# Completion waits between the GpSimd constant-building instructions in the setup block of a fused patch-embedding, attention and quantised-FFN kernel

A Trainium2 kernel in raw Bass, reviewed for correctness before it was run.

## The reference

~~~python
import numpy as np
import jax
import jax.numpy as jnp
def _softmax(x, axis=-1):
    return jax.nn.softmax(x, axis=axis)
def _gelu(x):
    return jax.nn.gelu(x, approximate=True)
def _silu(x):
    return jax.nn.silu(x)
def _sigmoid(x):
    return jax.nn.sigmoid(x)
def _layernorm(x, axis=-1, eps=1e-05):
    m = jnp.mean(x, axis=axis, keepdims=True)
    v = jnp.var(x, axis=axis, keepdims=True)
    return (x - m) / jnp.sqrt(v + eps)
def _scatter_add(tgt, idx, src, axis=0):
    return tgt.at[idx].add(src)
def _segment_sum(src, seg, n):
    return jax.ops.segment_sum(src, seg, n)
kernel_name = 'mk_early_fusion_d1_tok_img1024_r4_52950c'
def setup_inputs(seed: int=0):
    np.random.seed(seed)
    _w = jnp.asarray
    def _rec_inputs():
        import jax
        import jax.numpy as jnp
        _rk = jax.random.key(seed)
        x = -0.000222058 + 0.999998 * jax.random.normal(jax.random.fold_in(_rk, 1), (128, 3, 64, 64), jnp.float32)
        txt = 0.000354947 + 1.41246 * jax.random.normal(jax.random.fold_in(_rk, 2), (128, 32, 256), jnp.float32)
        return (x, txt)
    x, txt = _rec_inputs()
    def _L0_tok_setup():
        import jax, jax.numpy as jnp
        import numpy as np
        IMG, PS, C, OUT = (64, 16, 3, 256)
        NP = IMG // PS
        IN_FEAT = C * PS * PS
        key = jax.random.key(seed)
        k1, k2, k3, k4 = jax.random.split(key, 4)
        x = jax.random.normal(k1, (128, C, IMG, IMG), dtype=jnp.float32)
        W = jax.random.normal(k2, (OUT, IN_FEAT), dtype=jnp.float32) / np.sqrt(IN_FEAT)
        b = jax.random.normal(k3, (OUT,), dtype=jnp.float32) * 0.01
        pos_emb = jax.random.normal(k4, (NP * NP, OUT), dtype=jnp.float32)
        return {'x': x, 'W': W, 'b': b, 'pos_emb': pos_emb}
    _L0_tok_all = _L0_tok_setup()
    _L0_tok_in = {k: v for k, v in _L0_tok_all.items() if k in ('W', 'b', 'pos_emb')}
    del _L0_tok_all
    def _L0_attn_setup():
        import jax, jax.numpy as jnp
        import numpy as np
        B, S, E = (4, 512, 256)
        HIDDEN = 256
        HEADS = 16
        key = jax.random.key(seed)
        k0, k1, k2, k3, k4 = jax.random.split(key, 5)
        inputs = jax.random.normal(k0, (B, S, E), dtype=jnp.float32)
        W_qkv = jax.random.normal(k1, (E, 3 * HIDDEN), dtype=jnp.float32) * 0.02
        b_qkv = jnp.zeros((3 * HIDDEN,), dtype=jnp.float32)
        W_out = jax.random.normal(k2, (HIDDEN, HIDDEN), dtype=jnp.float32) * 0.02
        b_out = jnp.zeros((HIDDEN,), dtype=jnp.float32)
        return {'inputs': inputs, 'W_qkv': W_qkv, 'b_qkv': b_qkv, 'W_out': W_out, 'b_out': b_out}
    _L0_attn_all = _L0_attn_setup()
    _L0_attn_in = {k: v for k, v in _L0_attn_all.items() if k in ('W_qkv', 'b_qkv', 'W_out', 'b_out')}
    del _L0_attn_all
    def _L0_ffn_setup():
        import jax, jax.numpy as jnp
        import numpy as np
        LN_EPS = 0.001
        EPS = 1e-05
        QB = 128.0
        def ste_round(x):
            return x + jax.lax.stop_gradient(jnp.round(x) - x)
        key = jax.random.key(seed)
        k1, k2 = jax.random.split(key)
        x = jax.random.normal(k1, (4, 2048, 256), dtype=jnp.float32)
        weight = jax.random.normal(k2, (256, 256), dtype=jnp.float32) * 0.02
        ln_gamma = jnp.ones((256,), dtype=jnp.float32)
        ln_beta = jnp.zeros((256,), dtype=jnp.float32)
        return {'x': x, 'weight': weight, 'ln_gamma': ln_gamma, 'ln_beta': ln_beta}
    _L0_ffn_all = _L0_ffn_setup()
    _L0_ffn_in = {k: v for k, v in _L0_ffn_all.items() if k in ('weight', 'ln_gamma', 'ln_beta')}
    del _L0_ffn_all
    return {'x': x, 'txt': txt, 'L0_tok_W': _L0_tok_in['W'], 'L0_tok_b': _L0_tok_in['b'], 'L0_tok_pos_emb': _L0_tok_in['pos_emb'], 'L0_attn_W_qkv': _L0_attn_in['W_qkv'], 'L0_attn_b_qkv': _L0_attn_in['b_qkv'], 'L0_attn_W_out': _L0_attn_in['W_out'], 'L0_attn_b_out': _L0_attn_in['b_out'], 'L0_ffn_weight': _L0_ffn_in['weight'], 'L0_ffn_ln_gamma': _L0_ffn_in['ln_gamma'], 'L0_ffn_ln_beta': _L0_ffn_in['ln_beta']}
def reference(x, txt, L0_tok_W, L0_tok_b, L0_tok_pos_emb, L0_attn_W_qkv, L0_attn_b_qkv, L0_attn_W_out, L0_attn_b_out, L0_ffn_weight, L0_ffn_ln_gamma, L0_ffn_ln_beta):
    import jax
    import jax.numpy as jnp
    def _L0_tok_ref(x, W, b, pos_emb):
        import jax, jax.numpy as jnp
        import numpy as np
        IMG, PS, C, OUT = (64, 16, 3, 256)
        NP = IMG // PS
        IN_FEAT = C * PS * PS
        B = x.shape[0]
        p = x.reshape(B, C, NP, PS, NP, PS).transpose(0, 1, 2, 4, 3, 5)
        p = p.transpose(0, 2, 3, 1, 4, 5)
        p = p.reshape(B, NP * NP, IN_FEAT)
        out = jnp.einsum('bnf,of->bno', p, W) + b + pos_emb
        return out
    def _L0_attn_ref(inputs, W_qkv, b_qkv, W_out, b_out):
        import jax, jax.numpy as jnp
        import numpy as np
        B, S, E = (4, 512, 256)
        HIDDEN = 256
        HEADS = 16
        Bv, Sv, Ev = inputs.shape
        x = inputs @ W_qkv + b_qkv
        x = x.reshape(Bv, HEADS, Sv, -1)
        q, k, v = jnp.split(x, 3, axis=-1)
        scale = (2 * HIDDEN) ** (-0.5)
        qk = jnp.einsum('bhse,bhte->bhst', q, k) * scale
        mask = jnp.triu(jnp.full((Sv, Sv), -jnp.inf, dtype=qk.dtype), k=1)
        attn = jax.nn.softmax(qk + mask, axis=-1)
        sa = jnp.einsum('bhst,bhte->bhse', attn, v).reshape(Bv, Sv, -1)
        return sa @ W_out + b_out
    def _L0_ffn_ref(x, weight, ln_gamma, ln_beta):
        import jax, jax.numpy as jnp
        import numpy as np
        LN_EPS = 0.001
        EPS = 1e-05
        QB = 128.0
        def ste_round(x):
            return x + jax.lax.stop_gradient(jnp.round(x) - x)
        mu = jnp.mean(x, axis=-1, keepdims=True)
        var = jnp.var(x, axis=-1, keepdims=True)
        xn = (x - mu) * jax.lax.rsqrt(var + LN_EPS) * ln_gamma + ln_beta
        beta = jnp.mean(jnp.abs(weight))
        w_q = jnp.clip(ste_round(weight / (beta + EPS)), -1.0, 1.0)
        gamma = jnp.max(jnp.abs(xn))
        xq = jnp.clip(xn * QB / gamma, -QB + EPS, QB - EPS)
        y = jnp.einsum('bsd,du->bsu', xq, w_q)
        return y * (gamma * beta / QB)
    h = _L0_tok_ref(x, L0_tok_W, L0_tok_b, L0_tok_pos_emb)
    h = jnp.concatenate([h, txt], axis=1)
    h = h + _L0_attn_ref(_layernorm(h, axis=-1), L0_attn_W_qkv, L0_attn_b_qkv, L0_attn_W_out, L0_attn_b_out)
    h = h + _L0_ffn_ref(_layernorm(h, axis=-1), L0_ffn_weight, L0_ffn_ln_gamma, L0_ffn_ln_beta)
    return h
_drawn_inputs = setup_inputs
def setup_inputs(seed=0):
    import zlib
    import numpy as np
    out = dict(_drawn_inputs(seed))
    spreads = {'L0_attn_b_qkv': (0.0, 0.8),
     'L0_attn_b_out': (0.0, 0.1),
     'L0_ffn_ln_gamma': (1.0, 0.535),
     'L0_ffn_ln_beta': (0.0, 0.564)}
    factors = {'L0_tok_b': 8.0}
    for name, (base, spread) in spreads.items():
        noise = np.random.default_rng([zlib.crc32(name.encode()), seed]).standard_normal(out[name].shape)
        drawn = base * np.exp(spread * noise) if base else spread * noise
        out[name] = jnp.asarray(drawn.astype(out[name].dtype))
    for name, factor in factors.items():
        out[name] = (out[name] * factor).astype(out[name].dtype)
    return out
~~~

## The kernel before

This version failed with a data race:

~~~text
RaceCondition: Serialization hazard (Pool instruction with Q7 core 4 reading SBUF partitions 64-79 then Pool instruction with Q7 core 0 reading SBUF partitions 64-79): the earlier instruction is Pool instruction #8 and engine Pool is only synchronized with Pool instructions through #6 when the current instruction issues; two Q7 cores both reading, or both writing, the same 16 SBUF partitions at the same time can corrupt data and hang the Pool engine (seen on trn2 hardware). Make the Pool engine wait for the earlier instruction's completion before it issues the current one.
Earlier instruction:
I-69 :  PL TensorScalarAffineSelect out=[dt.float32@ident_set:[[128, 128], [1, 128]]] in=[R[Pool_val_1065353216_70], dt.float32@z2_set:[[768, 128], [1, 128]]] base=0 pattern=[[-1, 128]] channel_multiplier=1 compare_op=AluOpType.not_equal fill_value=nan  update:S[s_const]++1
Current instruction:
I-75 :  PL TensorScalarAffineSelect out=[dt.float32@mask_set+3072:[[48, 64], [1, 48]]] in=[R[Pool_val_-10374682_76], dt.float32@mask_set+3072:[[48, 64], [1, 48]]] base=0 pattern=[[-1, 48]] channel_multiplier=1 compare_op=AluOpType.is_ge fill_value=nan  update:S[s_const]++1
~~~

~~~python
from contextlib import ExitStack
import concourse.bass as bass
from concourse import mybir
F32 = mybir.dt.float32
ALU = mybir.AluOpType
ACT = mybir.ActivationFunctionType
AX = mybir.AxisListType
P = 128
ST = 16
R = 3
J = 16
D = 16
S = R * J
SP2 = 64
E = 256
QKV = 3 * E
KT = E // P
KX = 768 // P
UNITS = 8
SLOTS = 8
SCALE = float(2 * E) ** -0.5
MASKED = -3.0e38
LN_EPS = 1e-5
FFN_LN_EPS = 1e-3
QB = 128.0
CLIP = QB - 1e-5
def build(nc, x_patches, txt_whole, txt_part, tok_w, tok_b, pos, w_qkv, b_qkv, w_out, b_out, w_ffn,
          ln_gamma, ln_beta, out):
    with ExitStack() as ctx:
        def sb(name, shape, dt=F32):
            return ctx.enter_context(nc.sbuf_tensor(name, shape, dt))
        def sem(name):
            return ctx.enter_context(nc.semaphore(name))
        H = sb("H", [P, ST, R * E])
        XNT = sb("XNT", [P, ST, KT * R * P])
        wq_sb = sb("wq_sb", [P, KT, QKV])
        wo_sb = sb("wo_sb", [P, KT, E])
        wf_sb = sb("wf_sb", [P, KT, E])
        tw_sb = sb("tw_sb", [P, KX, E])
        bq_sb = sb("bq_sb", [P, QKV])
        bo_sb = sb("bo_sb", [P, E])
        posb = sb("posb", [P, E])
        gam = sb("gam", [P, KT])
        bet = sb("bet", [P, KT])
        mask = sb("mask", [P, S])
        ident = sb("ident", [P, P])
        half = sb("half", [P, R])
        pmax = sb("pmax", [P, ST])
        small = sb("small", [P, 16])
        xp = [sb(f"xp{i}", [P, KX, P]) for i in range(2)]
        emb = [sb(f"emb{i}", [P, E]) for i in range(2)]
        st1 = sb("st1", [P, R, 6])
        mv1 = sb("mv1", [P, R, 2])
        ve1 = sb("ve1", [P, R])
        rs1 = sb("rs1", [P, R])
        z1 = sb("z1", [P, R, E])
        hT = sb("hT", [P, KT, R * P])
        qkv = sb("qkv", [P, R, QKV])
        qT = [sb(f"qT{i}", [P, 32 * S + 16]) for i in range(2)]
        kT = [sb(f"kT{i}", [P, 32 * S + 16]) for i in range(2)]
        vT = [sb(f"vT{i}", [P, 64, D + 1]) for i in range(2)]
        Sm = [sb(f"Sm{i}", [P, SLOTS, S]) for i in range(2)]
        mx = [sb(f"mx{i}", [P, SLOTS]) for i in range(2)]
        Pr = [sb(f"Pr{i}", [P, SLOTS, SP2]) for i in range(4)]
        PT = [sb(f"PT{i}", [P, 4, P]) for i in range(2)]
        OT = sb("OT", [P, 32, S])
        O = sb("O", [P, S, 32])
        rc = sb("rc", [P, S])
        sa = sb("sa", [P, R, E])
        st2 = sb("st2", [P, R, 6])
        mv2 = sb("mv2", [P, R, 2])
        ve2 = sb("ve2", [P, 4, R])
        rs2 = sb("rs2", [P, R])
        z2 = sb("z2", [P, R, E])
        saT = z2[:].rearrange("p r e -> p (r e)").rearrange("p (k m) -> p k m", k=KT)
        zero = z2[:, 0, 0:P]
        psS = [ctx.enter_context(nc.psum_tensor(f"psS{i}", [P, SLOTS, SP2], F32)) for i in range(2)]
        psO = [ctx.enter_context(nc.psum_tensor(f"psO{i}", [P, 512], F32)) for i in range(2)]
        psP = ctx.enter_context(nc.psum_tensor("psP", [P, 4, P], F32))
        psA = [ctx.enter_context(nc.psum_tensor(f"psA{i}", [P, 512], F32)) for i in range(2)]
        psC = ctx.enter_context(nc.psum_tensor("psC", [P, 512], F32))
        w_in = sem("w_in")
        s_zero, s_const, s_prep, s_pool0 = sem("s_zero"), sem("s_const"), sem("s_prep"), sem("s_pool0")
        ld_x = [sem(f"ld_x{i}") for i in range(2)]
        ld_t = [sem(f"ld_t{i}") for i in range(2)]
        ld_e = [sem(f"ld_e{i}") for i in range(2)]
        e_mm, e_ev = sem("e_mm"), sem("e_ev")
        bn1, av1, pw1, r1, zz1 = sem("bn1"), sem("av1"), sem("pw1"), sem("r1"), sem("zz1")
        h_mm, h_ev = sem("h_mm"), sem("h_ev")
        q_mm, q_ev, qk_t = sem("q_mm"), sem("q_ev"), sem("qk_t")
        v_mm, v_ev = sem("v_mm"), sem("v_ev")
        s_mm, s_ev, s_max, s_sub, s_exp = sem("s_mm"), sem("s_ev"), sem("s_max"), sem("s_sub"), sem("s_exp")
        p_mm, p_ev, o_mm, o_ev = sem("p_mm"), sem("p_ev"), sem("o_mm"), sem("o_ev")
        o_t, o_rc, o_sa = sem("o_t"), sem("o_rc"), sem("o_sa")
        c_mm, c_ev, w_mm, w_ev, h_bias = sem("c_mm"), sem("c_ev"), sem("w_mm"), sem("w_ev"), sem("h_bias")
        bn2, av2, pw2, r2, zz2 = sem("bn2"), sem("av2"), sem("pw2"), sem("r2"), sem("zz2")
        t_mm, t_ev, a_max = sem("t_mm"), sem("t_ev"), sem("a_max")
        g_max, g_all, g_sc = sem("g_max"), sem("g_all"), sem("g_sc")
        x_sc, x_cl, y_mm, y_ev = sem("x_sc"), sem("x_cl"), sem("y_mm"), sem("y_ev")
        st_o = [sem(f"st_o{i}") for i in range(2)]
        def after(s, per, k):
            return s * per + k
        def alone(eng):
            eng.nop(nofuse=True)
        def A_bank(par, use):
            return psA[(par + use) % 2]
        def A_free(eng, s, use):
            if use < 2:
                if not (isinstance(s, int) and s == 0):
                    eng.wait_ge(v_ev, after(s - 1, 4, 3 + use))
            elif use == 2:
                eng.wait_ge(e_ev, after(s, 1, 1))
            elif use < 5:
                eng.wait_ge(h_ev, after(s, 2, use - 2))
            elif use < 11:
                eng.wait_ge(q_ev, after(s, 6, use - 4))
            else:
                eng.wait_ge(v_ev, after(s, 4, use - 10))
        def unit(s, par, n, prev, cur):
            if n >= 0:
                return (s, par, n) if cur else None
            return (s - 1, 1 - par, n + UNITS) if prev else None
        def half_count(s, n):
            return s * 2 + n // 4
        def pe_iteration(pe, s, par, prev, cur, nxt):
            for t in range(8):
                if cur:
                    c, hh = t % 4, t // 4
                    if t == 0:
                        pe.wait_ge(qk_t, after(s, 6, 6))
                    if t >= 2 or prev:
                        pe.wait_ge(s_ev, after(s, 8, t - 1))
                    alone(pe)
                    for slot in range(SLOTS):
                        for v in range(2):
                            g = 16 * hh + 2 * slot + v
                            mm = nc.tensor.matmul(psS[t % 2][64 * v:64 * v + 64, slot, 0:S],
                                                  qT[par][32 * c:32 * c + D, g * S:g * S + SP2],
                                                  kT[par][32 * c:32 * c + D, g * S:g * S + S],
                                                  start=True, stop=True)
                    mm.then_inc(s_mm, 1)
                if u := unit(s, par, t - 2, prev, cur):
                    us, up, un = u
                    pe.wait_ge(s_exp, after(us, 8, un + 1))
                    if un > 0 or not (isinstance(us, int) and us == 0):
                        pe.wait_ge(p_ev, after(us, 8, un))
                    for k in range(4):
                        mm = nc.tensor.transpose(psP[:, k, :], Pr[un % 4][:, 2 * k:2 * k + 2, :].rearrange("p a b -> p (a b)"),
                                                 ident[:])
                    mm.then_inc(p_mm, 1)
                if nxt:
                    pe_stage_a(pe, s + 1, 1 - par, t)
                if u := unit(s, par, t - 3, prev, cur):
                    us, up, un = u
                    c, hh = un % 4, un // 4
                    pe.wait_ge(p_ev, after(us, 8, un + 1))
                    if un == 0:
                        pe.wait_ge(v_ev, after(us, 4, 4))
                    if c == 0 and not (isinstance(us, int) and us == 0 and hh == 0):
                        pe.wait_ge(o_ev, half_count(us, un))
                    alone(pe)
                    for hu in range(2):
                        for kk in range(4):
                            for v in range(2):
                                g = c * 16 + (4 * hh + kk) * 2 + v
                                mm = nc.tensor.matmul(psO[hu][32 * c:32 * c + D + 1, (2 * kk + v) * S:(2 * kk + v + 1) * S],
                                                      vT[up][64 * hu:64 * hu + S, g, :],
                                                      PT[un % 2][64 * hu:64 * hu + S, kk, 64 * v:64 * v + S],
                                                      start=True, stop=True)
                    mm.then_inc(o_mm, 1)
                if prev:
                    pe_stage_c(pe, s - 1, t)
        def pe_stage_a(pe, s, par, t):
            if t == 0:
                pe.wait_ge(ld_x[par], half_of(s, par))
                A_free(pe, s, 0)
                for k in range(KX):
                    mm = nc.tensor.matmul(A_bank(par, 0)[:, 0:E], xp[par][:, k, :], tw_sb[:, k, :],
                                          start=(k == 0), stop=(k == KX - 1))
                mm.then_inc(e_mm, 1)
            if t == 3:
                pe.wait_ge(zz1, after(s, 3, 3))
                for k in range(KT):
                    A_free(pe, s, 1 + k)
                    for r in range(R):
                        mm = nc.tensor.transpose(A_bank(par, 1 + k)[:, r * P:(r + 1) * P], z1[:, r, k * P:(k + 1) * P],
                                                 ident[:])
                    mm.then_inc(h_mm, 1)
            if t in (4, 5, 6):
                r = t - 4
                pe.wait_ge(h_ev, after(s, 2, 2))
                for ch in range(2):
                    A_free(pe, s, 3 + 2 * r + ch)
                    for k in range(KT):
                        mm = nc.tensor.matmul(A_bank(par, 3 + 2 * r + ch)[:, 0:384], hT[:, k, r * P:(r + 1) * P],
                                              wq_sb[:, k, ch * 384:(ch + 1) * 384], start=(k == 0), stop=(k == KT - 1))
                    mm.then_inc(q_mm, 1)
            if t == 7:
                pe.wait_ge(q_ev, after(s, 6, 6))
                vcol = qkv[:].rearrange("p r (j c) -> p (r j) c", c=S)
                for q in range(4):
                    A_free(pe, s, 9 + q)
                    alone(pe)
                    for i in range(4):
                        e = 32 + 4 * q + i
                        mm = nc.tensor.transpose(A_bank(par, 9 + q)[0:S, i * P:(i + 1) * P], vcol[:, :, e], ident[:])
                    mm.then_inc(v_mm, 1)
        def half_of(s, par):
            return (s - par) * 8 + 16
        def pe_stage_c(pe, s, t):
            if t == 4:
                pe.wait_ge(o_sa, after(s, 1, 1))
                for k in range(KT):
                    if k > 0:
                        pe.wait_ge(c_ev, after(s, 2, 1))
                    elif not (isinstance(s, int) and s == 0):
                        pe.wait_ge(t_ev, after(s - 1, 2, 2))
                    for r in range(R):
                        mm = nc.tensor.transpose(psC[:, r * P:(r + 1) * P], sa[:, r, k * P:(k + 1) * P], ident[:])
                    mm.then_inc(c_mm, 1)
            if t == 5:
                pe.wait_ge(c_ev, after(s, 2, 2))
                for r in range(R):
                    if r > 0:
                        pe.wait_ge(w_ev, after(s, 3, r))
                    for k in range(KT):
                        mm = nc.tensor.matmul(psC[:, 0:E], saT[:, k, r * P:(r + 1) * P], wo_sb[:, k, :],
                                              start=(k == 0), stop=(k == KT - 1))
                    mm.then_inc(w_mm, 1)
            if t == 7:
                pe.wait_ge(zz2, after(s, 3, 3))
                for k in range(KT):
                    pe.wait_ge(*((w_ev, after(s, 3, 3)) if k == 0 else (t_ev, after(s, 2, 1))))
                    for r in range(R):
                        mm = nc.tensor.transpose(psC[:, r * P:(r + 1) * P], z2[:, r, k * P:(k + 1) * P], ident[:])
                    mm.then_inc(t_mm, 1)
        def act_iteration(act, s, par, prev, cur, nxt):
            for t in range(8):
                if u := unit(s, par, t - 2, prev, cur):
                    us, up, un = u
                    act.wait_ge(p_mm, after(us, 8, un + 1))
                    if un >= 2 or not (isinstance(us, int) and us == 0):
                        act.wait_ge(o_mm, after(us, 8, un - 1))
                    nc.scalar.activation(PT[un % 2][:], psP[:], ACT.Copy).then_inc(p_ev, 1)
                if nxt and t == 3:
                    if not (isinstance(s, int) and s == -1):
                        act.wait_ge(q_mm, after(s, 6, 6))
                    for k in range(KT):
                        act.wait_ge(h_mm, after(s + 1, 2, k + 1))
                        nc.scalar.activation(hT[:, k, :], A_bank(1 - par, 1 + k)[:, 0:R * P], ACT.Copy).then_inc(h_ev, 1)
                if nxt and t == 7:
                    if not (isinstance(s, int) and s < 1):
                        act.wait_ge(o_mm, after(s - 1, 8, 8))
                    for q in range(4):
                        act.wait_ge(v_mm, after(s + 1, 4, q + 1))
                        src = A_bank(1 - par, 9 + q)[0:S, :].rearrange("p (e g u v) -> p u g v e", e=4, u=2, v=2)
                        for hu in range(2):
                            dst = vT[1 - par][64 * hu:64 * hu + S, :, 4 * q:4 * q + 4].rearrange(
                                "p (g v) e -> p g v e", v=2)
                            a = nc.scalar.activation(dst, src[:, hu], ACT.Copy)
                        a.then_inc(v_ev, 1)
                if cur:
                    act.wait_ge(s_sub, after(s, 8, t + 1))
                    nc.scalar.activation(Pr[t % 4][:, :, 0:S], Pr[t % 4][:, :, 0:S], ACT.Exp).then_inc(s_exp, 1)
                if (u := unit(s, par, t - 3, prev, cur)) and u[2] % 4 == 3:
                    us, up, un = u
                    hh = un // 4
                    act.wait_ge(o_mm, after(us, 8, un + 1))
                    if hh == 0 and not (isinstance(us, int) and us == 0):
                        act.wait_ge(o_t, after(us - 1, 1, 1))
                    for hu in range(2):
                        dst = OT[:, 16 * hh:16 * hh + 16, :].rearrange("p (k u v) s -> p u k v s", u=2, v=2)[:, hu]
                        src = psO[hu][:, 0:8 * S].rearrange("p (k v s) -> p k v s", k=4, v=2)
                        a = nc.scalar.activation(dst, src, ACT.Copy)
                    a.then_inc(o_ev, 1)
                if prev and t == 4:
                    if not (isinstance(s, int) and s == 1):
                        act.wait_ge(t_mm, after(s - 2, 2, 2))
                    for k in range(KT):
                        act.wait_ge(c_mm, after(s - 1, 2, k + 1))
                        nc.scalar.activation(saT[:, k, :], psC[:, 0:R * P], ACT.Copy).then_inc(c_ev, 1)
                if prev and t == 7:
                    for k in range(KT):
                        act.wait_ge(t_mm, after(s - 1, 2, k + 1))
                        dst = XNT[:, bass.ds(s - 1, 1), k * R * P:(k + 1) * R * P]
                        nc.scalar.activation(dst, psC[:, 0:R * P].unsqueeze(1), ACT.Identity, bias=bet[:, k:k + 1],
                                             scale=gam[:, k:k + 1]).then_inc(t_ev, 1)
        def pool_iteration(pool, s, par, prev, cur, nxt):
            for t in range(8):
                if cur:
                    pool.wait_ge(s_max, after(s, 8, t + 1))
                    if t >= 4 or prev:
                        pool.wait_ge(p_mm, after(s, 8, t - 3))
                    nc.gpsimd.tensor_tensor(Pr[t % 4][:, :, 0:S], Sm[t % 2][:],
                                            mx[t % 2][:].unsqueeze(2).to_broadcast([P, SLOTS, S]),
                                            ALU.subtract).then_inc(s_sub, 1)
                if nxt and t == 2:
                    pool.wait_ge(av1, after(s + 1, 3, 3))
                    alone(pool)
                    nc.gpsimd.tensor_scalar(ve1[:], mv1[:, :, 1], LN_EPS, None, ALU.add).then_inc(pw1, 1)
                    pool.wait_ge(pw1, after(s + 1, 1, 1))
                    if not (isinstance(s, int) and s == -1):
                        pool.wait_ge(zz1, after(s, 3, 3))
                    nc.gpsimd.tensor_tensor(rs1[:], ve1[:], half[:], ALU.pow).then_inc(r1, 1)
                if prev and t == 6:
                    pool.wait_ge(av2, after(s - 1, 3, 3))
                    alone(pool)
                    v = mv2[:, :, 1]
                    steps = [
                        lambda: nc.gpsimd.tensor_scalar(ve2[:, 0, :], v, LN_EPS, None, ALU.add),
                        lambda: nc.gpsimd.tensor_tensor(ve2[:, 1, :], ve2[:, 0, :], half[:], ALU.pow),
                        lambda: nc.gpsimd.tensor_tensor(ve2[:, 2, :], ve2[:, 1, :], ve2[:, 1, :], ALU.mult),
                        lambda: nc.gpsimd.tensor_tensor(ve2[:, 2, :], ve2[:, 2, :], v, ALU.mult),
                        lambda: nc.gpsimd.tensor_scalar(ve2[:, 2, :], ve2[:, 2, :], FFN_LN_EPS, None, ALU.add),
                        lambda: nc.gpsimd.tensor_tensor(ve2[:, 3, :], ve2[:, 2, :], half[:], ALU.pow),
                    ]
                    for k, step in enumerate(steps):
                        step().then_inc(pw2, 1)
                        pool.wait_ge(pw2, after(s - 1, 6, k + 1))
                        alone(pool)
                    if not (isinstance(s, int) and s == 1):
                        pool.wait_ge(zz2, after(s - 2, 3, 3))
                    nc.gpsimd.tensor_tensor(rs2[:], ve2[:, 1, :], ve2[:, 3, :], ALU.mult).then_inc(r2, 1)
        def dve_iteration(dve, s, par, prev, cur, nxt):
            n, p = s + 1, 1 - par
            for t in range(8):
                if nxt and t == 1:
                    dve.wait_ge(e_mm, after(n, 1, 1))
                    if not (isinstance(s, int) and s < 1):
                        dve.wait_ge(ld_e[p], (s - 1 - p) * 24 + 48)
                    nc.vector.tensor_tensor(emb[p][:], A_bank(p, 0)[:, 0:E], posb[:], ALU.add).then_inc(e_ev, 1)
                if cur:
                    dve.wait_ge(s_mm, after(s, 8, t + 1))
                    if t >= 2 or prev:
                        dve.wait_ge(s_sub, after(s, 8, t - 1))
                    nc.vector.scalar_tensor_tensor(Sm[t % 2][:], psS[t % 2][:, :, 0:S], SCALE,
                                                   mask[:].unsqueeze(1).to_broadcast([P, SLOTS, S]),
                                                   ALU.mult, ALU.add).then_inc(s_ev, 1)
                    dve.wait_ge(s_ev, after(s, 8, t + 1))
                    nc.vector.tensor_reduce(mx[t % 2][:], Sm[t % 2][:], AX.X, ALU.max).then_inc(s_max, 1)
                if nxt and t == 2:
                    dve.wait_ge(ld_e[p], (n - p) * 24 + 48)
                    dve.wait_ge(ld_t[p], (n - p) * 16 + 32)
                    stats(dve, n, st1, mv1, bn1, av1)
                if nxt and t == 3:
                    dve.wait_ge(r1, after(n, 1, 1))
                    if not (isinstance(s, int) and s == -1):
                        dve.wait_ge(h_mm, after(s, 2, 2))
                    for r in range(R):
                        nc.vector.tensor_scalar(z1[:, r, :].unsqueeze(1), H[:, bass.ds(n, 1), r * E:(r + 1) * E], mv1[:, r, 0:1],
                                                rs1[:, r:r + 1], ALU.subtract, ALU.mult).then_inc(zz1, 1)
                if nxt and t in (4, 5, 6):
                    r = t - 4
                    if not (isinstance(s, int) and s == -1):
                        if r == 0:
                            dve.wait_ge(v_mm, after(s, 4, 4))
                            dve.wait_ge(qk_t, after(s, 6, 6))
                    for ch in range(2):
                        dve.wait_ge(q_mm, after(n, 6, 2 * r + ch + 1))
                        nc.vector.tensor_tensor(qkv[:, r, ch * 384:(ch + 1) * 384], A_bank(p, 3 + 2 * r + ch)[:, 0:384],
                                                bq_sb[:, ch * 384:(ch + 1) * 384], ALU.add).then_inc(q_ev, 1)
                    if r == 0 and not (isinstance(s, int) and s < 1):
                        dve.wait_ge(s_mm, after(s - 1, 8, 8))
                    dve.wait_ge(q_ev, after(n, 6, 2 * r + 2))
                    rows = qkv[:, r, :].rearrange("p (j c) -> p j c", c=S)
                    for dst, c0 in ((qT[p], 0), (kT[p], 16)):
                        view = dst[:, 0:32 * S].rearrange("p (g s) -> p s g", s=S)[:, r * J:(r + 1) * J, :]
                        nc.vector.transpose(view, rows[:, :, c0:c0 + 32]).then_inc(qk_t, 1)
                if prev and t == 3:
                    dve.wait_ge(o_ev, after(s - 1, 2, 2))
                    nc.vector.transpose(O[:], OT[:].rearrange("p g s -> p s g")).then_inc(o_t, 1)
                    dve.wait_ge(o_t, after(s - 1, 1, 1))
                    nc.vector.reciprocal(rc[:], O[:, :, D]).then_inc(o_rc, 1)
                    dve.wait_ge(o_rc, after(s - 1, 1, 1))
                    if not (isinstance(s, int) and s == 1):
                        dve.wait_ge(c_mm, after(s - 2, 2, 2))
                    nc.vector.tensor_tensor(sa[:].rearrange("p r (j e) -> p (r j) e", e=D), O[:, :, 0:D],
                                            rc[:].unsqueeze(2).to_broadcast([P, S, D]), ALU.mult).then_inc(o_sa, 1)
                if prev and t == 5:
                    for r in range(R):
                        dve.wait_ge(w_mm, after(s - 1, 3, r + 1))
                        h = H[:, bass.ds(s - 1, 1), r * E:(r + 1) * E]
                        nc.vector.tensor_tensor(h, h, psC[:, 0:E].unsqueeze(1), ALU.add).then_inc(w_ev, 1)
                if prev and t == 6:
                    dve.wait_ge(w_ev, after(s - 1, 3, 3))
                    h = H[:, bass.ds(s - 1, 1), :].rearrange("p a (r e) -> p (a r) e", r=R)
                    nc.vector.tensor_tensor(h, h, bo_sb[:].unsqueeze(1).to_broadcast([P, R, E]),
                                            ALU.add).then_inc(h_bias, 1)
                    dve.wait_ge(h_bias, after(s - 1, 1, 1))
                    stats(dve, s - 1, st2, mv2, bn2, av2)
                if prev and t == 7:
                    dve.wait_ge(r2, after(s - 1, 1, 1))
                    if not (isinstance(s, int) and s == 1):
                        dve.wait_ge(t_mm, after(s - 2, 2, 2))
                    for r in range(R):
                        nc.vector.tensor_scalar(z2[:, r, :].unsqueeze(1), H[:, bass.ds(s - 1, 1), r * E:(r + 1) * E],
                                                mv2[:, r, 0:1], rs2[:, r:r + 1], ALU.subtract, ALU.mult).then_inc(zz2, 1)
                    dve.wait_ge(t_ev, after(s - 1, 2, 2))
                    nc.vector.tensor_reduce(pmax[:, bass.ds(s - 1, 1)], XNT[:, bass.ds(s - 1, 1), :], AX.X, ALU.max,
                                            apply_absolute_value=True).then_inc(a_max, 1)
        def stats(dve, s, st, mv, bn, av):
            alone(dve)
            for r in range(R):
                nc.vector.bn_stats(st[:, r, :], H[:, bass.ds(s, 1), r * E:(r + 1) * E]).then_inc(bn, 1)
            dve.wait_ge(bn, after(s, 3, 3))
            alone(dve)
            for r in range(R):
                nc.vector.bn_aggr(mv[:, r, :], st[:, r, :]).then_inc(av, 1)
        def sp_iteration(sp, s, par, prev, cur, nxt):
            if not nxt:
                return
            n, p = s + 1, 1 - par
            if not (isinstance(s, int) and s < 1):
                sp.wait_ge(e_mm, after(s - 1, 1, 1))
                sp.wait_ge(ld_t[p], (s - 1 - p) * 16 + 32)
            sp.dma_start(xp[p][:].rearrange("p k m -> p (k m)").unsqueeze(1),
                         x_patches[bass.ds(n, 1)].rearrange("s p f -> p s f")).then_inc(ld_x[p], 16)
            sp.dma_start(H[48:P, bass.ds(n, 1), :], txt_whole[bass.ds(n, 1)].rearrange("s p f -> p s f")).then_inc(ld_t[p], 16)
            sp.dma_start(H[40:48, bass.ds(n, 1), E:3 * E], txt_part[bass.ds(n, 1)].rearrange("s p f -> p s f")).then_inc(ld_t[p], 16)
            sp.wait_ge(e_ev, after(n, 1, 1))
            for r, (a, b) in enumerate(((0, 48), (48, 88), (88, 128))):
                sp.dma_start(H[0:b - a, bass.ds(n, 1), r * E:(r + 1) * E], emb[p][a:b, :].unsqueeze(1)).then_inc(ld_e[p], 16)
        def pipeline(eng, iteration):
            iteration(eng, -1, 1, False, False, True)
            iteration(eng, 0, 0, False, True, True)
            with eng.Fori(0, (ST - 2) // 2) as i:
                iteration(eng, i * 2 + 1, 1, True, True, True)
                iteration(eng, i * 2 + 2, 0, True, True, True)
            iteration(eng, ST - 1, 1, True, True, False)
            iteration(eng, ST, 0, True, False, False)
        with nc.Block() as block:
            @block.sync
            def _(sp):
                def load(dst, src):
                    sp.dma_start(dst, src).then_inc(w_in, 16)
                load(tw_sb[:], tok_w.rearrange("(k p) n -> p k n", p=P))
                for r, (a, b) in enumerate(((0, 48), (48, 88), (88, 128))):
                    rows = pos[r:16:3, :]
                    load(posb[a:b, :], rows.unsqueeze(1).to_broadcast([(b - a) // 8, 8, E]))
                load(emb[0][:], tok_b.partition_broadcast(P))
                load(wq_sb[:], w_qkv.rearrange("(k p) n -> p k n", p=P))
                load(bq_sb[:], b_qkv.partition_broadcast(P))
                load(wo_sb[:], w_out.rearrange("(k p) n -> p k n", p=P))
                load(bo_sb[:], b_out.partition_broadcast(P))
                load(wf_sb[:], w_ffn.rearrange("(k p) n -> p k n", p=P))
                with nc.allow_non_contiguous_dma(reason="256 values"):
                    load(gam[:], ln_gamma.rearrange("(k p) -> p k", p=P))
                    load(bet[:], ln_beta.rearrange("(k p) -> p k", p=P))
            @block.gpsimd
            def _(pool):
                nc.gpsimd.memset(zero, 0.0).then_inc(s_zero, 1)
                nc.gpsimd.memset(mask[:], 0.0).then_inc(s_zero, 1)
                pool.wait_ge(s_zero, 2)
                nc.gpsimd.affine_select(out=ident[:], in_=zero, compare_op=ALU.not_equal, fill=1.0, base=0,
                                        pattern=[[-1, P]], channel_multiplier=1).then_inc(s_const, 1)
                for v in range(2):
                    m = mask[64 * v:64 * v + 64, :]
                    nc.gpsimd.affine_select(out=m, in_=m, compare_op=ALU.is_ge, fill=MASKED, base=0,
                                            pattern=[[-1, S]], channel_multiplier=1).then_inc(s_const, 1)
                pool.wait_ge(s_prep, 1)
                nc.gpsimd.partition_all_reduce(small[:, 1:2], small[:, 0:1], P, bass.bass_isa.ReduceOp.add).then_inc(s_pool0, 1)
            @block.vector
            def _(dve):
                prep = [0]
                def step(ins):
                    prep[0] += 1
                    ins.then_inc(s_prep, 1)
                    dve.wait_ge(s_prep, prep[0])
                dve.wait_ge(w_in, 16 * 12)
                step(nc.vector.tensor_reduce(small[:, 0:1], wf_sb[:].rearrange("p k n -> p (k n)"), AX.X, ALU.add,
                                             apply_absolute_value=True))
                for b in range(2):
                    nc.vector.memset(qT[b][:, 32 * S:], 0.0).then_inc(s_zero, 1)
                    nc.vector.memset(vT[b][:, :, D:D + 1], 1.0).then_inc(s_zero, 1)
                    nc.vector.memset(psO[b][:], 0.0).then_inc(s_zero, 1)
                for b in range(4):
                    nc.vector.memset(Pr[b][:], 0.0).then_inc(s_zero, 1)
                nc.vector.memset(half[:], -0.5).then_inc(s_zero, 1)
                step(nc.vector.tensor_tensor(posb[:], posb[:], emb[0][:], ALU.add))
                dve.wait_ge(s_pool0, 1)
                step(nc.vector.tensor_scalar(small[:, 2:3], small[:, 1:2], 1.0 / (E * E), None, ALU.mult))
                step(nc.vector.tensor_scalar(small[:, 3:4], small[:, 2:3], 1e-5, 0.5, ALU.add, ALU.mult))
                step(nc.vector.tensor_scalar(small[:, 4:5], small[:, 3:4], -1.0, None, ALU.mult))
                flat = wf_sb[:].rearrange("p k n -> p (k n)")
                below = hT[:].rearrange("p k n -> p (k n)")[:, 0:KT * E]
                step(nc.vector.tensor_scalar(below, flat, small[:, 4:5], None, ALU.is_lt))
                step(nc.vector.scalar_tensor_tensor(flat, flat, small[:, 3:4], below, ALU.is_gt, ALU.subtract))
        with nc.Block() as block:
            @block.sync
            def _(sp):
                pipeline(sp, sp_iteration)
            @block.tensor
            def _(pe):
                pipeline(pe, pe_iteration)
            @block.scalar
            def _(act):
                pipeline(act, act_iteration)
            @block.gpsimd
            def _(pool):
                pipeline(pool, pool_iteration)
            @block.vector
            def _(dve):
                pipeline(dve, dve_iteration)
        xq = [xp[i][:].rearrange("p k m -> p (k m)")[:, 0:KT * R * P] for i in range(2)]
        yo = [z1, z2]
        ybanks = [psS[0], psS[1], psP, psA[0], psA[1], psC]
        ybank = [b[:].rearrange("p a b -> p (a b)") if len(b[:].shape) == 3 else b[:] for b in ybanks]
        with nc.Block() as block:
            @block.gpsimd
            def _(pool):
                pool.wait_ge(g_max, 1)
                nc.gpsimd.partition_all_reduce(small[:, 6:7], small[:, 5:6], P, bass.bass_isa.ReduceOp.max).then_inc(g_all, 1)
            @block.vector
            def _(dve):
                nc.vector.tensor_reduce(small[:, 5:6], pmax[:], AX.X, ALU.max).then_inc(g_max, 1)
                dve.wait_ge(g_all, 1)
                nc.vector.reciprocal(small[:, 7:8], small[:, 6:7]).then_inc(g_sc, 1)
                nc.vector.tensor_scalar(small[:, 8:9], small[:, 6:7], small[:, 2:3], 1.0 / QB, ALU.mult,
                                        ALU.mult).then_inc(g_sc, 1)
                dve.wait_ge(g_sc, 2)
                def dve_pair(i):
                    for b in range(2):
                        s = i * 2 + b
                        if not isinstance(i, int):
                            dve.wait_ge(y_mm, s * 3 - 3)
                        nc.vector.tensor_scalar(xq[b].unsqueeze(1), XNT[:, bass.ds(s, 1), :], QB, small[:, 7:8],
                                                ALU.mult, ALU.mult).then_inc(x_sc, 1)
                        dve.wait_ge(x_sc, s + 1)
                        nc.vector.tensor_scalar(xq[b], xq[b], CLIP, -CLIP, ALU.min, ALU.max).then_inc(x_cl, 1)
                        if not isinstance(i, int):
                            dve.wait_ge(st_o[b], i * 16)
                        for r in range(R):
                            dve.wait_ge(y_mm, s * 3 + r + 1)
                            nc.vector.scalar_tensor_tensor(yo[b][:, r, :].unsqueeze(1), ybank[3 * b + r][:, 0:E].unsqueeze(1),
                                                           small[:, 8:9], H[:, bass.ds(s, 1), r * E:(r + 1) * E],
                                                           ALU.mult, ALU.add).then_inc(y_ev, 1)
                dve_pair(0)
                with dve.Fori(1, ST // 2) as i:
                    dve_pair(i)
            @block.tensor
            def _(pe):
                def pe_pair(i):
                    for b in range(2):
                        s = i * 2 + b
                        pe.wait_ge(x_cl, s + 1)
                        if not isinstance(i, int):
                            pe.wait_ge(y_ev, s * 3 - 3)
                        for r in range(R):
                            for k in range(KT):
                                mm = nc.tensor.matmul(ybank[3 * b + r][:, 0:E], xq[b][:, (k * R + r) * P:(k * R + r + 1) * P],
                                                      wf_sb[:, k, :], start=(k == 0), stop=(k == KT - 1))
                            mm.then_inc(y_mm, 1)
                pe_pair(0)
                with pe.Fori(1, ST // 2) as i:
                    pe_pair(i)
            @block.sync
            def _(sp):
                with sp.Fori(0, ST // 2) as i:
                    for b in range(2):
                        s = i * 2 + b
                        sp.wait_ge(y_ev, s * 3 + 3)
                        sp.dma_start(out[bass.ds(s, 1)].rearrange("s p f -> p s f"),
                                     yo[b][:].rearrange("p r e -> p (r e)").unsqueeze(1)).then_inc(st_o[b], 16)
                for b in range(2):
                    sp.wait_ge(st_o[b], 16 * (ST // 2))
def kernel(x, txt, L0_tok_W, L0_tok_b, L0_tok_pos_emb, L0_attn_W_qkv, L0_attn_b_qkv, L0_attn_W_out, L0_attn_b_out,
           L0_ffn_weight, L0_ffn_ln_gamma, L0_ffn_ln_beta):
    import numpy as np
    import concourse.bacc as bacc
    from concourse.bass_utils import run_bass_kernel_spmd
    p = np.ascontiguousarray(x).reshape(ST, 8, 3, 4, 16, 4, 16).transpose(2, 4, 6, 0, 3, 5, 1)
    p = p.reshape(KX, P, ST, 16, 8)
    order = [n for r in range(R) for n in range(r, 16, R)]
    p = np.ascontiguousarray(p[:, :, :, order].transpose(2, 1, 0, 3, 4)).reshape(ST, P, KX * P)
    t = np.ascontiguousarray(txt).reshape(ST, 8, 32 * E)
    whole = np.ascontiguousarray(t[:, :, 2 * E:].reshape(ST, 8, 10, R * E).transpose(0, 2, 1, 3)).reshape(ST, 80, R * E)
    part = np.ascontiguousarray(t[:, :, 0:2 * E])
    arrays = {
        "x_patches": p, "txt_whole": whole, "txt_part": part, "tok_w": np.ascontiguousarray(np.transpose(L0_tok_W)),
        "tok_b": L0_tok_b, "pos": L0_tok_pos_emb, "w_qkv": L0_attn_W_qkv, "b_qkv": L0_attn_b_qkv,
        "w_out": L0_attn_W_out, "b_out": L0_attn_b_out, "w_ffn": L0_ffn_weight, "ln_gamma": L0_ffn_ln_gamma,
        "ln_beta": L0_ffn_ln_beta,
    }
    arrays = {n: np.ascontiguousarray(a) for n, a in arrays.items()}
    nc = bacc.Bacc("TRN2", target_bir_lowering=False, num_devices=1)
    args = [nc.dram_tensor(n, a.shape, mybir.dt.from_np(a.dtype), kind="ExternalInput").ap() for n, a in arrays.items()]
    args.append(nc.dram_tensor("out", (ST, P, R * E), F32, kind="ExternalOutput").ap())
    build(nc, *args)
    got = run_bass_kernel_spmd(nc, [arrays], core_ids=[0]).results[0]["out"]
    return np.ascontiguousarray(np.reshape(got, (ST, 16, 8, R * E)).transpose(0, 2, 1, 3)).reshape(128, 48, E)
~~~

## The change

The setup block builds the identity matrix and the two 64-row causal masks on GpSimd, then reduces the FFN weight magnitudes across partitions. The change makes GpSimd wait for each `affine_select` to complete before issuing the next, and for all three before `partition_all_reduce`. An instruction that starts at partition 64 therefore never overlaps one whose Q7 cores own those partitions natively. The pipelined main block and the final FFN block are unchanged.

~~~diff
--- before.py
+++ after.py
@@ -453,11 +453,13 @@
                 pool.wait_ge(s_zero, 2)
                 nc.gpsimd.affine_select(out=ident[:], in_=zero, compare_op=ALU.not_equal, fill=1.0, base=0,
                                         pattern=[[-1, P]], channel_multiplier=1).then_inc(s_const, 1)
                 for v in range(2):
+                    pool.wait_ge(s_const, v + 1)
                     m = mask[64 * v:64 * v + 64, :]
                     nc.gpsimd.affine_select(out=m, in_=m, compare_op=ALU.is_ge, fill=MASKED, base=0,
                                             pattern=[[-1, S]], channel_multiplier=1).then_inc(s_const, 1)
+                pool.wait_ge(s_const, 3)
                 pool.wait_ge(s_prep, 1)
                 nc.gpsimd.partition_all_reduce(small[:, 1:2], small[:, 0:1], P, bass.bass_isa.ReduceOp.add).then_inc(s_pool0, 1)
             @block.vector
             def _(dve):
~~~

## The check

The check is the build for the chip, then a run in the instruction-level simulator with its race detector on. The run must end, and the outputs must be finite and agree with the reference within bounds. The ways it can end:

A. it passes
B. a data race: two accesses to the same memory (SBUF, PSUM or DRAM) that nothing orders, a PSUM bank conflict among them
C. a semaphore race: a wait that different increments can meet, or an increment or clear that is not ordered with a wait and can change what the wait sees
D. deadlock or hang: instructions wait on each other for ever, whether the build finds the cycle, the simulator stops, or the run times out
E. NaN or inf turns up in an output or on the way
F. wrong values: finite, but they differ from the reference by more than the check allows
G. a read of memory that was never written or still holds another tile's data, or an access out of bounds
H. the build refuses the kernel: no space, an operand or instruction that the hardware rules do not allow, or a check of the builder such as low-precision accumulation
I. the chip stops the program with an error

## The review, before the run

**Reported hazard.** The mask select with `v=1` starts at partition 64, so Q7 core 0 reads partitions 64-79 while core 4 may still read them for `ident`. The Trainium skill's GPSIMD reference says consecutive Pool instructions are no barrier between cores. `s_const` has only three increments, all from these selects. `pool.wait_ge(s_const, v + 1)` waits for 1, then 2, and `pool.wait_ge(s_const, 3)` covers the reduce. Each threshold equals everything issued so far, so the waits are exact and cannot hang.

**Least trusted: `s_zero` in the same block.** GpSimd increments it twice, for `zero` and `mask`, then executes `pool.wait_ge(s_zero, 2)`. The vector block increments it as well: six from the `qT`/`vT`/`psO` memsets, four from `Pr` and one from `half`, 11 in all.

The vector engine reaches those memsets after `dve.wait_ge(w_in, 16 * 12)` and its own `s_prep` step. Neither depends on GpSimd. Its first GpSimd dependency, `dve.wait_ge(s_pool0, 1)`, comes after all 11 increments.

No ordering therefore places the vector increments after the Pool wait. A value of 2 could be two Pool memsets, one of each, or two vector memsets. In the last case, by the `s_zero` wait alone, `affine_select` may read `zero` or `mask` before it is filled.

Twelve weight DMAs make the Pool memsets win in time, but that is not an ordering. The earlier run stopped at the third select, probably before any vector increment, so its silence about `s_zero` proves little. The new waits use `s_const` and do not touch this.

**Other setup.**
- `w_in`: 1+3+1+1+1+1+1+1+2 = 12 loads against `16 * 12`; safe.
- `s_prep` has only vector increments and `s_pool0` has one Pool increment; safe.
- `below` borrows `hT`, and `zero` borrows `z2`; both are used only before the block boundary.

**Pipeline semaphores.** Every other compute semaphore has one producing engine. `ld_t` gets 32 per use, `ld_e` 48 and `ld_x` 16, matching `(n - p) * 16 + 32`, `(n - p) * 24 + 48` and `half_of`. SP reissues only behind `e_mm`, `ld_t` and `e_ev`. In the register loop at `s=1`, `after(s - 2, 2, 2)` is 0, which is harmless.

**PSUM.**
- `psA` has 13 uses per supertile, so parity flips. `A_free` maps use 0 to the third `v_ev`, use 1 to the fourth, use 2 to `e_ev`, and so on; all match.
- `psS` changes row tile only after `s_ev` for unit t-2.
- `psO` waits for `o_ev` when `c == 0`; its unwritten partitions are zeroed in setup.
- `psC` alternates through `c_ev`, `w_ev` and `t_ev`.

**SBUF reuse.** `Pr` waits for `p_mm` of four units ago, `PT` for `o_mm` of two ago, and `Sm`/`mx` for `s_sub`. `vT` and `qT`/`kT` wait on supertile s-1. `saT` over `z2` is guarded by `t_mm`, and the later `z2` write follows `w_mm`. All hold.

**Deadlock.** Steps t=3 through t=7 were followed across PE, ACT, Pool and DVE. Each wait points at work earlier in the other engines' streams.

**Layout and numerics.**
- Head h is partition group h, because three 768-wide rows make one 48×48 block.
- The `vT` index `c*16+(4*hh+kk)*2+v` matches the ACT rearrangement.
- The mask keeps row ≥ column; -3e38 plus a score stays finite.
- The ternary weights, chained layer norms and scale `gamma*beta/128` match the reference.
- Reads of `Pr` columns 48-63 and the `qT` tail are initialised.

**Final block.** `y_mm`, `y_ev` and `st_o` thresholds match two-deep reuse.

**Build.** The earlier version already reached the simulator; added waits give the builder nothing new.

Chances: A 29%, B 7%, C 55%, D 2%, E 1%, F 3%, G 1%, H 1%, I 1%.
Forecast: C

## The result

The version failed with a semaphore race.

~~~text
SemaphoreRace: DVE (I-88) increments semaphore 101:s_zero from 2 to 3 and is not ordered after Pool (I-71)'s wait for it >= 2, which can be met by Pool (I-66) (incremented it to 1), Pool (I-67) (incremented it to 2) and also by Pool (I-66) (incremented it to 1) and this update: on hardware the wait may pass after either.
~~~

## The repair

A later version passed the same check. Against the failing version:

~~~diff
--- before.py
+++ after.py
@@ -80,7 +80,7 @@
         psA = [ctx.enter_context(nc.psum_tensor(f"psA{i}", [P, 512], F32)) for i in range(2)]
         psC = ctx.enter_context(nc.psum_tensor("psC", [P, 512], F32))
         w_in = sem("w_in")
-        s_zero, s_const, s_prep, s_pool0 = sem("s_zero"), sem("s_const"), sem("s_prep"), sem("s_pool0")
+        s_zero, s_one, s_const, s_prep, s_pool0 = sem("s_zero"), sem("s_one"), sem("s_const"), sem("s_prep"), sem("s_pool0")
         ld_x = [sem(f"ld_x{i}") for i in range(2)]
         ld_t = [sem(f"ld_t{i}") for i in range(2)]
         ld_e = [sem(f"ld_e{i}") for i in range(2)]
@@ -472,12 +472,12 @@
                 step(nc.vector.tensor_reduce(small[:, 0:1], wf_sb[:].rearrange("p k n -> p (k n)"), AX.X, ALU.add,
                                              apply_absolute_value=True))
                 for b in range(2):
-                    nc.vector.memset(qT[b][:, 32 * S:], 0.0).then_inc(s_zero, 1)
-                    nc.vector.memset(vT[b][:, :, D:D + 1], 1.0).then_inc(s_zero, 1)
-                    nc.vector.memset(psO[b][:], 0.0).then_inc(s_zero, 1)
+                    nc.vector.memset(qT[b][:, 32 * S:], 0.0).then_inc(s_one, 1)
+                    nc.vector.memset(vT[b][:, :, D:D + 1], 1.0).then_inc(s_one, 1)
+                    nc.vector.memset(psO[b][:], 0.0).then_inc(s_one, 1)
                 for b in range(4):
-                    nc.vector.memset(Pr[b][:], 0.0).then_inc(s_zero, 1)
-                nc.vector.memset(half[:], -0.5).then_inc(s_zero, 1)
+                    nc.vector.memset(Pr[b][:], 0.0).then_inc(s_one, 1)
+                nc.vector.memset(half[:], -0.5).then_inc(s_one, 1)
                 step(nc.vector.tensor_tensor(posb[:], posb[:], emb[0][:], ALU.add))
                 dve.wait_ge(s_pool0, 1)
                 step(nc.vector.tensor_scalar(small[:, 2:3], small[:, 1:2], 1.0 / (E * E), None, ALU.mult))
~~~

## Which parts matter

Each of these was run through the same check:

- only the part of the repair at lines 83 to 83 (from `s_zero, s_const, s_prep, s_pool0 = sem("s_zero"), sem("s_const"), sem(`) of the failing version: failed with a semaphore race, as before

## Why

The fault is one semaphore counted by two engines. In the setup block GpSimd fills `zero` and `mask`, each with `.then_inc(s_zero, 1)`, and then executes `pool.wait_ge(s_zero, 2)`. That is the only wait on `s_zero` in the kernel, and it means "both GpSimd memsets are done".

The vector block increments the same semaphore. Its `for b in range(2)` loop does so three times a trip, on `qT`, `vT` and `psO`. The `Pr` loop adds four and `half` adds one, so 2*3 + 4 + 1 = 11 increments come from the vector engine.

Nothing holds those 11 behind the GpSimd wait. Before them the vector engine only waits for `dve.wait_ge(w_in, 16 * 12)` and for its own `s_prep` step. Its first wait on a GpSimd result, `dve.wait_ge(s_pool0, 1)`, comes after all 11.

The message follows from this. In the simulated run the GpSimd memsets came first: I-66 took `s_zero` to 1 and I-67 took it to 2. I-88 then took it from 2 to 3, so it is the first vector increment, which in code order is the memset of the `qT[0]` tail.

Nothing orders I-88 after the wait, so the checker considers another order: I-66 plus I-88 also make 2. The wait could then pass while I-67 is unfinished. I-67 is the second GpSimd increment, the memset of `mask`. The observed order was harmless; what is refused is that the count does not determine which events happened.

The reviewed change did not create this. The `s_zero` lines are the same in the version before it. That run stopped at the third select, the mask half at partition 64, and reported another hazard. The added `pool.wait_ge(s_const, v + 1)` and `pool.wait_ge(s_const, 3)` concern only `s_const`. They remain in the version that passed, where the Q7 hazard did not return.

The repair declares `s_one` and moves all 11 vector increments to it. `s_zero` then has exactly two increments, both from GpSimd, so reaching 2 can only mean that both memsets completed. This cures the fault, because the wait now has one meaning. No wait uses `s_one`; the passing run shows that no further wait on those memsets was needed for this check.

The part run decides what matters. Line 83 alone, which only declares the new semaphore, failed with a semaphore race as before. The cure is the five-line edit of the `.then_inc` calls; the declaration only supplies the name they use.

The evidence does not settle whether moving fewer than 11 increments would do. By the code each one is equally unordered, but partial moves were not run. A vector wait for the GpSimd memsets ahead of the first vector increment would put the 11 after both memsets, though not after the GpSimd wait itself; not run. The message lists one GpSimd increment plus I-88, and does not say whether two vector increments alone could meet the wait.

## On a chip

The tool states that "on hardware the wait may pass after either", so the wait is not reliable there, but no run on a chip is shown. By the code, harm looks unlikely: the vector increments come only after 12 weight DMAs and a reduction. Also, the Trainium skill's GPSIMD Engine Reference says each Q7 core takes the next instruction after its own share of the last, so a completed `ident` select suggests every core has passed its share of both memsets; that is an inference, not a measurement.

## The review in hindsight

The review was right in letter and cause. The deciding step was to count the producers of `s_zero` on both engines, find two from GpSimd and 11 from the vector engine, and then look for an order: "No ordering therefore places the vector increments after the Pool wait." It compared the place of `dve.wait_ge(s_pool0, 1)` with the memsets and did not accept the 12 weight DMAs as an order. The tool's simulated order, 2 before 3, is the timing it predicted.

It also rightly discounted the earlier run, saying "its silence about `s_zero` proves little", because that run stopped at the third select.

One claim goes beyond the message. It says `affine_select` "may read `zero` or `mask` before it is filled" if two vector memsets meet the wait. The message names only the mix of one GpSimd memset and one vector memset. The `ident` select covers the same 128 partitions as the `zero` memset, so each core would read what it wrote itself, though nothing shown says that this alone makes the read safe. This does not touch the forecast.

## What to carry to other kernels

For every wait on a semaphore, list all increments of that semaphore on every engine, those nobody waits for included, and ask which sets of them can reach the threshold. If more than one set can, because another engine's increment is not held back, the threshold does not prove which work is done, even where timing makes one order all but certain; give that engine its own semaphore. After a repair of a fault that stopped a run early, check again the neighbouring code that the run never reached, since its silence there says nothing.
